# Final summation of the experts stage: more chunks summed on the tensor engine, warm-up matmuls before them, and per-chunk output stores

A Trainium2 kernel in raw Bass, reviewed for correctness before it was run.

## The reference

~~~python
import numpy as np
import jax
import jax.numpy as jnp
def _softmax(x, axis=-1):
    return jax.nn.softmax(x, axis=axis)
def _gelu(x):
    return jax.nn.gelu(x, approximate=True)
def _silu(x):
    return jax.nn.silu(x)
def _sigmoid(x):
    return jax.nn.sigmoid(x)
def _layernorm(x, axis=-1, eps=1e-05):
    m = jnp.mean(x, axis=axis, keepdims=True)
    v = jnp.var(x, axis=axis, keepdims=True)
    return (x - m) / jnp.sqrt(v + eps)
def _scatter_add(tgt, idx, src, axis=0):
    return tgt.at[idx].add(src)
def _segment_sum(src, seg, n):
    return jax.ops.segment_sum(src, seg, n)
kernel_name = 'mk_decoder_preln_d1_seqx_r4_e0352e'
def setup_inputs(seed: int=0):
    np.random.seed(seed)
    _w = jnp.asarray
    def _rec_inputs():
        import jax
        import jax.numpy as jnp
        _rk = jax.random.key(seed)
        x = -0.0002928 + 1 * jax.random.normal(jax.random.fold_in(_rk, 1), (4, 512, 256), jnp.float32)
        _lenS = 512 - jax.random.randint(jax.random.fold_in(_rk, 7), (4,), 0, max(1, 512 // 4) + 1, jnp.int32)
        _lenS2 = 1601 - jax.random.randint(jax.random.fold_in(_rk, 8), (4,), 0, max(1, 1601 // 4) + 1, jnp.int32)
        _ctx_1024P = jax.random.normal(jax.random.fold_in(_rk, 11), (4, 16, 256), jnp.float32)
        _ctx_1024c = jax.random.dirichlet(jax.random.fold_in(_rk, 511), 0.3 * jnp.ones((16,), jnp.float32), (4, 1601))
        _ctx_1024t = jnp.einsum('bsk,bkd->bsd', _ctx_1024c, _ctx_1024P)
        _ctx_1024t = _ctx_1024t * jax.lax.rsqrt(jnp.mean(jnp.square(_ctx_1024t)) + 1e-12) * 0.953939
        ctx_1024 = -1.39393e-06 + 0.999914 * (_ctx_1024t + 0.3 * jax.random.normal(jax.random.fold_in(_rk, 611), (4, 1601, 256), jnp.float32))
        return (x, ctx_1024)
    x, ctx_1024 = _rec_inputs()
    def _L0_attn_setup():
        import jax, jax.numpy as jnp
        import numpy as np
        N_HEADS = 16
        D_MODEL = 256
        D_HEAD = 64
        MAX_SEQ_LEN = 256
        def _pos_bias(rel_pos_bias, T):
            i = jnp.arange(T)[:, None]
            j = jnp.arange(T)[None, :]
            idx = jnp.clip(MAX_SEQ_LEN - 1 - (i - j), 0, MAX_SEQ_LEN - 1)
            bias = rel_pos_bias[:, idx]
            return jnp.where((j <= i)[None], bias, 0.0)
        key = jax.random.key(seed)
        ks = jax.random.split(key, 7)
        std = np.sqrt(2.0 / (D_MODEL + D_HEAD)).astype(np.float32)
        hd = N_HEADS * D_HEAD
        Wq = jax.random.normal(ks[0], (D_MODEL, hd), jnp.float32) * std
        Wk = jax.random.normal(ks[1], (D_MODEL, hd), jnp.float32) * std
        Wv = jax.random.normal(ks[2], (D_MODEL, hd), jnp.float32) * std
        Wo = jax.random.normal(ks[3], (hd, D_MODEL), jnp.float32) * (1.0 / np.sqrt(hd))
        bo = jnp.zeros((D_MODEL,), jnp.float32)
        rel_pos_bias = jax.random.normal(ks[4], (N_HEADS, MAX_SEQ_LEN), jnp.float32) * 0.02
        x = jax.random.normal(ks[5], (4, 256, D_MODEL), jnp.float32)
        return {'x': x, 'Wq': Wq, 'Wk': Wk, 'Wv': Wv, 'Wo': Wo, 'bo': bo, 'rel_pos_bias': rel_pos_bias}
    _L0_attn_all = _L0_attn_setup()
    _L0_attn_in = {k: v for k, v in _L0_attn_all.items() if k in ('Wq', 'Wk', 'Wv', 'Wo', 'bo', 'rel_pos_bias')}
    del _L0_attn_all
    def _L0_xattn_setup():
        import jax, jax.numpy as jnp
        import numpy as np
        DIM = 256
        H = 16
        DH = DIM // H
        EPS = 1.1920928955078125e-07
        def _rms_norm(t, gamma):
            var = jnp.mean(jnp.square(t), axis=-1, keepdims=True)
            return t * jax.lax.rsqrt(var + EPS) * gamma
        key = jax.random.key(seed)
        ks = jax.random.split(key, 6)
        b, n, m = (2, 512, 512)
        x = jax.random.normal(ks[0], (b, n, DIM), dtype=jnp.float32)
        c = jax.random.normal(ks[1], (b, m, DIM), dtype=jnp.float32)
        Wq = jax.random.normal(ks[2], (DIM, DIM), dtype=jnp.float32) * 0.02
        bq = jnp.zeros((DIM,), dtype=jnp.float32)
        Wkv = jax.random.normal(ks[3], (2 * DIM, DIM), dtype=jnp.float32) * 0.02
        bkv = jnp.zeros((2 * DIM,), dtype=jnp.float32)
        q_gamma = jnp.ones((DH,), dtype=jnp.float32)
        k_gamma = jnp.ones((DH,), dtype=jnp.float32)
        return {'x': x, 'c': c, 'Wq': Wq, 'bq': bq, 'Wkv': Wkv, 'bkv': bkv, 'q_gamma': q_gamma, 'k_gamma': k_gamma}
    _L0_xattn_all = _L0_xattn_setup()
    _L0_xattn_in = {k: v for k, v in _L0_xattn_all.items() if k in ('Wq', 'bq', 'Wkv', 'bkv', 'q_gamma', 'k_gamma')}
    del _L0_xattn_all
    def _L0_ffn_setup():
        import jax, jax.numpy as jnp
        import numpy as np
        B, S, H = (2, 512, 256)
        I = 128
        E_R, E_Z = (32, 8)
        E_T = E_R + E_Z
        K = 6
        SCALE = 2.5
        W_INIT = 0.02
        key = jax.random.key(seed)
        k0, k1, k2, k3 = jax.random.split(key, 4)
        return {'hidden_states': jax.random.normal(k0, (B, S, H), jnp.float32), 'classifier_weight': jax.random.normal(k1, (E_T, H), jnp.float32) * W_INIT, 'e_score_correction_bias': jnp.zeros((E_T,), jnp.float32), 'gate_up_proj': jax.random.normal(k2, (E_T, 2 * I, H), jnp.float32) * W_INIT, 'down_proj': jax.random.normal(k3, (E_R, H, I), jnp.float32) * W_INIT}
    _L0_ffn_all = _L0_ffn_setup()
    _L0_ffn_in = {k: v for k, v in _L0_ffn_all.items() if k in ('classifier_weight', 'e_score_correction_bias', 'gate_up_proj', 'down_proj')}
    del _L0_ffn_all
    return {'x': x, 'ctx_1024': ctx_1024, 'L0_attn_Wq': _L0_attn_in['Wq'], 'L0_attn_Wk': _L0_attn_in['Wk'], 'L0_attn_Wv': _L0_attn_in['Wv'], 'L0_attn_Wo': _L0_attn_in['Wo'], 'L0_attn_bo': _L0_attn_in['bo'], 'L0_attn_rel_pos_bias': _L0_attn_in['rel_pos_bias'], 'L0_xattn_Wq': _L0_xattn_in['Wq'], 'L0_xattn_bq': _L0_xattn_in['bq'], 'L0_xattn_Wkv': _L0_xattn_in['Wkv'], 'L0_xattn_bkv': _L0_xattn_in['bkv'], 'L0_xattn_q_gamma': _L0_xattn_in['q_gamma'], 'L0_xattn_k_gamma': _L0_xattn_in['k_gamma'], 'L0_ffn_classifier_weight': _L0_ffn_in['classifier_weight'], 'L0_ffn_e_score_correction_bias': _L0_ffn_in['e_score_correction_bias'], 'L0_ffn_gate_up_proj': _L0_ffn_in['gate_up_proj'], 'L0_ffn_down_proj': _L0_ffn_in['down_proj']}
def reference(x, ctx_1024, L0_attn_Wq, L0_attn_Wk, L0_attn_Wv, L0_attn_Wo, L0_attn_bo, L0_attn_rel_pos_bias, L0_xattn_Wq, L0_xattn_bq, L0_xattn_Wkv, L0_xattn_bkv, L0_xattn_q_gamma, L0_xattn_k_gamma, L0_ffn_classifier_weight, L0_ffn_e_score_correction_bias, L0_ffn_gate_up_proj, L0_ffn_down_proj):
    import jax
    import jax.numpy as jnp
    def _L0_attn_ref(x, Wq, Wk, Wv, Wo, bo, rel_pos_bias):
        import jax, jax.numpy as jnp
        import numpy as np
        N_HEADS = 16
        D_MODEL = 256
        D_HEAD = 64
        MAX_SEQ_LEN = 256
        def _pos_bias(rel_pos_bias, T):
            i = jnp.arange(T)[:, None]
            j = jnp.arange(T)[None, :]
            idx = jnp.clip(MAX_SEQ_LEN - 1 - (i - j), 0, MAX_SEQ_LEN - 1)
            bias = rel_pos_bias[:, idx]
            return jnp.where((j <= i)[None], bias, 0.0)
        B, T, _ = x.shape
        H, dh = (N_HEADS, D_HEAD)
        q = (x @ Wq).reshape(B, T, H, dh).transpose(0, 2, 1, 3)
        k = (x @ Wk).reshape(B, T, H, dh).transpose(0, 2, 1, 3)
        v = (x @ Wv).reshape(B, T, H, dh).transpose(0, 2, 1, 3)
        logits = jnp.einsum('bhqd,bhkd->bhqk', q, k)
        i = jnp.arange(T)[:, None]
        j = jnp.arange(T)[None, :]
        causal = jnp.where(j > i, -jnp.inf, 0.0)
        logits = logits + causal[None, None] + _pos_bias(rel_pos_bias, T)[None]
        logits = logits / dh
        probs = jax.nn.softmax(logits, axis=-1)
        out = jnp.einsum('bhqk,bhkd->bhqd', probs, v)
        out = out.transpose(0, 2, 1, 3).reshape(B, T, H * dh)
        return out @ Wo + bo
    def _L0_xattn_ref(x, c, Wq, bq, Wkv, bkv, q_gamma, k_gamma):
        import jax, jax.numpy as jnp
        import numpy as np
        DIM = 256
        H = 16
        DH = DIM // H
        EPS = 1.1920928955078125e-07
        def _rms_norm(t, gamma):
            var = jnp.mean(jnp.square(t), axis=-1, keepdims=True)
            return t * jax.lax.rsqrt(var + EPS) * gamma
        b, n, _ = x.shape
        m = c.shape[1]
        q = x @ Wq.T + bq
        q = q.reshape(b, n, H, DH).transpose(0, 2, 1, 3)
        kv = c @ Wkv.T + bkv
        kv = kv.reshape(b, m, H, DH, 2).transpose(0, 2, 1, 3, 4)
        k = kv[..., 0]
        v = kv[..., 1]
        q = _rms_norm(q, q_gamma)
        k = _rms_norm(k, k_gamma)
        scale = 1.0 / jnp.sqrt(jnp.asarray(DH, dtype=q.dtype))
        scores = jnp.einsum('bhnd,bhmd->bhnm', q, k) * scale
        attn = jax.nn.softmax(scores, axis=-1)
        out = jnp.einsum('bhnm,bhmd->bhnd', attn, v)
        out = out.transpose(0, 2, 1, 3).reshape(b, n, H * DH)
        return out
    def _L0_ffn_ref(hidden_states, classifier_weight, e_score_correction_bias, gate_up_proj, down_proj):
        import jax, jax.numpy as jnp
        import numpy as np
        B, S, H = (2, 512, 256)
        I = 128
        E_R, E_Z = (32, 8)
        E_T = E_R + E_Z
        K = 6
        SCALE = 2.5
        W_INIT = 0.02
        orig_shape = hidden_states.shape
        x = hidden_states.reshape(-1, H).astype(jnp.float32)
        T = x.shape[0]
        logits = x @ classifier_weight.T
        scores = jax.nn.softmax(logits, axis=-1)
        _, topk_idx = jax.lax.top_k(scores + e_score_correction_bias[None, :], K)
        topk_w = jnp.take_along_axis(scores, topk_idx, axis=1) * SCALE
        w_full = jnp.zeros((T, E_T), jnp.float32).at[jnp.arange(T)[:, None], topk_idx].add(topk_w)
        zero_w = w_full[:, E_R:].sum(axis=-1, keepdims=True)
        out0 = x * zero_w
        routed_w = w_full[:, :E_R].T
        def body(out, xs):
            Wgu, Wd, we = xs
            gate, up = jnp.split(x @ Wgu.T, 2, axis=-1)
            y = jax.nn.silu(gate) * up @ Wd.T
            return (out + we[:, None] * y, None)
        out, _ = jax.lax.scan(body, out0, (gate_up_proj[:E_R], down_proj, routed_w))
        return out.reshape(orig_shape).astype(hidden_states.dtype)
    x = x + _L0_attn_ref(_layernorm(x, axis=-1), L0_attn_Wq, L0_attn_Wk, L0_attn_Wv, L0_attn_Wo, L0_attn_bo, L0_attn_rel_pos_bias)
    x = x + _L0_xattn_ref(_layernorm(x, axis=-1), ctx_1024, L0_xattn_Wq, L0_xattn_bq, L0_xattn_Wkv, L0_xattn_bkv, L0_xattn_q_gamma, L0_xattn_k_gamma)
    x = x + _L0_ffn_ref(_layernorm(x, axis=-1), L0_ffn_classifier_weight, L0_ffn_e_score_correction_bias, L0_ffn_gate_up_proj, L0_ffn_down_proj)
    return x
_drawn_inputs = setup_inputs
def setup_inputs(seed=0):
    import zlib
    import numpy as np
    out = dict(_drawn_inputs(seed))
    spreads = {'L0_attn_bo': (0.0, 0.1),
     'L0_xattn_bq': (0.0, 0.488),
     'L0_xattn_bkv': (0.0, 0.1),
     'L0_xattn_q_gamma': (1.0, 0.6),
     'L0_xattn_k_gamma': (1.0, 0.6),
     'L0_ffn_e_score_correction_bias': (0.0, 0.1)}
    factors = {'L0_attn_rel_pos_bias': 200.0, 'L0_ffn_gate_up_proj': 8.0, 'L0_ffn_down_proj': 8.0}
    for name, (base, spread) in spreads.items():
        noise = np.random.default_rng([zlib.crc32(name.encode()), seed]).standard_normal(out[name].shape)
        drawn = base * np.exp(spread * noise) if base else spread * noise
        out[name] = jnp.asarray(drawn.astype(out[name].dtype))
    for name, factor in factors.items():
        out[name] = (out[name] * factor).astype(out[name].dtype)
    return out
~~~

## The kernel before

This version passed the check below.

Parts that the change does not touch are left out, as marked.

~~~python
import math
from collections import namedtuple
from contextlib import ExitStack
import concourse.bass as bass
from concourse import mybir
F32 = mybir.dt.float32
F32R = mybir.dt.float32r
I32 = mybir.dt.int32
ALU = mybir.AluOpType
ACT = mybir.ActivationFunctionType
AX = mybir.AxisListType
P = 128
B, T, D = 4, 512, 256
KD = D // P
TT = T // P
H = 16
DH = 64
PAIRS = H // 2
HD = H * DH
BIAS_LEN = 256
MASKED = -1.0e30
M_KEYS = 1601
XD = D // H
E_ROUTED, E_ALL, TOP_K, INTER = 32, 40, 6, 128
ROUTE_SCALE = 2.5
TILES = B * TT
LN_EPS = 1e-5
RMS_EPS = 1.1920928955078125e-07
RSQRT_MAGIC = 0x5F3759DF
REGION = B * T
N_TILES = TILES * TOP_K + E_ROUTED
IDLE = 1 + E_ROUTED * REGION
TRASH = IDLE + P
LANES = 4
SPARE = P
ROW = D + 3 * TOP_K
# ... lines 37 to 73 left out
def self_attention(nc, held, x, wq, wk, wv, wo, bo, bias_rev, ext_scratch, x1, rows, parts):
    STEPS = PAIRS * TT
    LAG_T = 2
    LAG_PV = 4
    SLOTS = 6
    SCORES = 3
    OUTS = PAIRS + 2
    BIAS_W = T + P
    NORM_X_AT = 12
    LOAD_X_AT = 15
    ADD_BO_AT = 20
    LOAD_XN_AT = 27
    LOADS_AT = STEPS * B - 5
    HALVES_AT = STEPS * B + 3
    NORM_AT = STEPS * B + 5
    FIRST = 26 - STEPS
    LAST = STEPS * B + LOAD_X_AT + 1
    CLEARED = E_ROUTED * B * T // P // (STEPS * B)
    PT_K = (TT - 1) * P
    PT_W = (TT - 1) * (PT_K + P) + P
    FILLS = {26: [("xt", 1, 0), ("xt", 1, 1)], 28: [("q", 1, 0)], 29: [("k", 1, 0)],
# ... lines 95 to 111 left out
    with ExitStack() as ctx:
        def sb(name, shape, dt=F32):
            return ctx.enter_context(nc.sbuf_tensor("sa_" + name, shape, dt))
        def bank(name):
            return ctx.enter_context(nc.psum_tensor("sa_" + name, [P, 512], F32))
        def sem(name):
            return held.enter_context(nc.semaphore("sa_" + name))
# ... lines 119 to 524 left out
        def finished(eng):
            eng.wait_ge(fill_psum, len(what))
            eng.wait_ge(fill_out, dve_out[-1])
            eng.wait_ge(x1_out, 16 * B)
# ... lines 529 to 532 left out
def cross_attention(nc, held, finished, psum_left, x1, ctx_t, wq_t, bq, wkv_t, bkv, q_gamma, k_gamma, x2, cls_t, score_bias, rows,
                    picked, sent):
    SAFE = 40.0
    ROWS = 2 * XD
    QUADS = H // 4
    KT = -(-M_KEYS // P)
    GROUPS = [(0, 4), (4, 8), (8, 12), (12, KT)]
    KB_OF = [0, 1, 0, 2]
    SLOTS = QUADS * KT
    LAG_PV = 2
    RING = 6
    TURNED = 3
    Q_RING = 6
    SPAN = 402
    SPAN_AT = [0, 400, 800, M_KEYS - SPAN]
    PLAN = [("kv", 0), ("kv", 1), ("kv", 2), ("kv", 3), ("o", 0), ("x", 0), ("x", 1), ("kv", 4),
# ... lines 549 to 553 left out
    RMS_AT = [4, 16, 23, 26]
    NORM_K_AT = [7, 8, 9, 10, 19, 20, 21, 22, 26, 27, 28, 29, 30]
    SPLIT_AFTER = 3
    CUTS = -(-KT // 2)
    CUT_AT = {4: 2, 6: 3, 12: 4, 17: 5, 21: 6}
    CUT_NEXT_AT = {31: 0, 33: 1}
    SQUARE_Q_AT = 10
    RMS_Q_AT = 11
    NORM_Q_AT = 14
    GAIN_Q_AT = 15
    CUT_Q_AT = [16, 29]
    LOAD_AT = {5: 4, 7: 5, 13: 6}
    LOAD_NEXT_AT = {18: 0, 22: 1, 32: 2, 34: 3}
    LOAD_X_AT = 15
    STORE_AT = 6
    NORM_X_AT = 44
    O_AT = 4
    PRO_BANKS = [6, 7, 0, 1, 2, 3, 4, 5]
    ROUTED = B - 1
    ROUTE = {(B - 2, 42): ("rx", 0, 0), (B - 2, 44): ("rx", 0, 1), (B - 2, 45): ("rl", 0, 0),
# ... lines 574 to 576 left out
    ROUTE_CONSTS_AT = (B - 2, 36)
    ROUTE_LOADS_AT = (B - 2, 30)
    ROUTE_LOAD_AT = {(B - 2, 30): 0, (B - 2, 32): 1, (B - 1, 16): 2}
    ROUTE_NORM_AT = {(B - 2, 38): 0, (B - 1, 1): 1, (B - 1, 17): 2}
    ROUTE_EXP_AT = {(B - 2, 48): 0, (B - 1, 12): 1, (B - 1, 28): 2}
    ROUTE_STORE_AT = {(B - 1, 5): 0, (B - 1, 20): 1, (B - 1, 36): 2}
    SEND_FROM = 2
    SEND_LAG = 3
    WEIGHTS_AT = (B - 1, 21)
    MORE_CONSTS_AT = (B - 2, 44)
    HUGE = 3.0e38
    FAR = 1.0e6
# ... lines 589 to 593 left out
    def slots_of(b):
        return range(O_AT + 1) if b == B else range(SLOTS)
    def step_of(b, s):
        if (b, s) in ROUTE:
# ... lines 598 to 607 left out
    for b in range(-1, B + 1):
        for s in slots_of(b):
# ... lines 610 to 614 left out
            kind = step_of(b, s)[0]
            f = len(fill_at)
            bank = PRO_BANKS[f % 8] if b < 0 else 7 - group % 2
            fill_at[b, s], bank_at[f], before[f] = f, bank, holder.get(bank)
            holder[bank] = f
            if kind in ("kt", "qt") or b < 0 and kind in ("x", "kv"):
                n_act += 1
            else:
                n_dve += 1
            act_out[f], dve_out[f] = n_act, n_dve
            if kind in ("kv", "kt", "x", "q", "qt"):
                prepared[b + 1] = f
    def fill_of(batch, kind, i):
        return fill_at[batch - 1, PLAN.index((kind, i))]
    with ExitStack() as ctx:
        def sb(name, shape, dt=F32):
            return ctx.enter_context(nc.sbuf_tensor("xa_" + name, shape, dt))
        def sem(name):
            return held.enter_context(nc.semaphore("xa_" + name))
# ... lines 634 to 707 left out
        banks = ctx.enter_context(nc.psum_tensor("xa_banks", [P, 8, 512], F32))
# ... lines 709 to 759 left out
        def sq_at(c):
            return 4 if c == KT - 1 else c % 4
        def cut_size(g):
            return min(M_KEYS - 2 * g * P, 2 * P)
# ... lines 764 to 787 left out
        def run_sync(sp, first_weights):
# ... lines 789 to 792 left out
            for b in range(-1, B + 1):
                nb = b + 1
                for s in slots_of(b):
# ... lines 796 to 812 left out
                    if (b, s) in ROUTE_LOAD_AT:
# ... lines 814 to 817 left out
                        elif r == 1:
                            sp.wait_ge(q_tok_ready, 2 * B)
                        else:
                            sp.wait_ge(xr_out, 16)
                        sp.dma_start(xr[r], x2[r].rearrange("(t p) d -> p t d", p=P)).then_inc(xr_in[r], 16)
# ... lines 823 to 829 left out
        def run_gpsimd(pool, more_consts):
# ... lines 831 to 866 left out
            def cut_q(batch, half):
                if half == 0:
                    pool.wait_ge(q_ready, batch + 1)
                else:
                    pool.wait_ge(prep_psum, fill_of(batch, "qt", 3) + 1)
                n = TT * H // 2
# ... lines 873 to 879 left out
            def numbered(dst, pattern, base, channel):
# ... lines 881 to 883 left out
                made = numbers[:, 0:n]
                if len(pattern) == 2:
                    made = made.rearrange("p (a b) -> p a b", b=pattern[1][1])
                chain.then_wait(pool.tensor_copy(dst, made))
# ... lines 888 to 921 left out
            for b in range(-1, B + 1):
                nb = b + 1
                for s in slots_of(b):
# ... lines 925 to 952 left out
                    if s in NORM_K_AT:
                        norm_k(nb, NORM_K_AT.index(s))
                    if s in CUT_NEXT_AT and nb + 1 < B:
                        cut(nb + 1, CUT_NEXT_AT[s])
# ... lines 957 to 966 left out
                    if s in CUT_Q_AT:
                        cut_q(nb, CUT_Q_AT.index(s))
            while sends < ROUTED * TT * TOP_K:
                send(sends)
                sends += 1
        def run_tensor(pe):
# ... lines 973 to 1042 left out
            def prepare(b, s):
# ... lines 1044 to 1067 left out
                elif kind == "rk":
                    last = rank(i, bank_at[f])
                else:
                    last = turn_heads((b * SLOTS + s) // KT - 1, bank_at[f])
                last.then_inc(prep_psum, 1)
            def scores(j, shifted):
# ... lines 1074 to 1078 left out
                if shifted:
                    parts.append(q_shift[:, g, :])
                for k, q in enumerate(parts):
                    for i in range(4):
                        rows = slice(ROWS * i, ROWS * (i + 1))
                        keys = (ones[rows, 0:m] if k == 2
                                else k_aug[b % 2][rows, g, c * P:c * P + m])
                        last = pe.matmul(banks[0:m, 2 * ((n + i // 2) % 3) + i % 2, :], keys, q[rows, :],
                                         start=(k == 0), stop=(k == len(parts) - 1))
                        if i % 2 == 1 and k == len(parts) - 1:
                            last.then_inc(s_psum, 1)
            def times_v(j):
# ... lines 1091 to 1156 left out
        def run_scalar(act):
# ... lines 1158 to 1163 left out
            def evacuate(b, s):
# ... lines 1165 to 1182 left out
                elif kind == "x":
                    act.activation(xt[:, i, :], banks[:, bank_at[f], :], ACT.Copy
                                   ).then_inc(prep_out_act, 1)
                else:
                    act.activation(q_aug[i % 2][:, (4 * nb + i // 2) % Q_RING, :],
                                   banks[:, bank_at[f], :], ACT.Copy).then_inc(prep_out_act, 1)
            def high_first(s):
# ... lines 1190 to 1218 left out
                if s in CUT_Q_AT:
                    half, n = CUT_Q_AT.index(s), TT * H // 2
                    if half == 0:
                        act.wait_ge(q_ready, 1)
                    else:
                        act.wait_ge(prep_psum, fill_of(0, "qt", 3) + 1)
                    act.activation(q_hi.rearrange("p t (h a d) -> p (t h) a d", a=2, d=XD),
                                   q_heads[:, half * n:(half + 1) * n, :].unsqueeze(2)
                                   .to_broadcast([P, n, 2, XD]), ACT.Copy).then_inc(q0_hi_done, 1)
            for b in range(-1, B):
                for s in slots_of(b):
                    if b < 0 and step_of(b, s) is not None and step_of(b, s)[0] == "kv":
                        evacuate(b, s)
                    if b < 0:
                        high_first(s)
                    for n in range(2 * (b * SLOTS + s), 2 * (b * SLOTS + s) + 2) if b >= 0 else ():
                        _, _, _, m = quad(n // 2)
                        act.wait_ge(s_psum, n + 1)
# ... lines 1237 to 1254 left out
        def first_norm(dve):
# ... lines 1256 to 1260 left out
            chain.then_wait(dve.tensor_tensor(gain[:], gammas[:, 0, :], gammas[:, 1, :], ALU.mult))
            chain.then_wait(dve.tensor_reduce(bound[:], gain[:], AX.X, ALU.max,
                                              apply_absolute_value=True))
            dve.tensor_scalar(unsafe[:], bound[:], SAFE / 4.0, None, ALU.is_gt)
            dve.tensor_scalar(gain[:], gain[:], float(XD) ** -0.5, None, ALU.mult
                              ).then_inc(gain_done, 1)
        def run_vector(dve):
            chain = Chain(dve, dve_chain)
            def newton(out, x, tmp, done=None):
# ... lines 1270 to 1274 left out
                if done is not None:
                    last.then_inc(done, 1)
                else:
                    chain.then_wait(last)
            def rms_part(part, squares, total, out, tmp, done):
# ... lines 1280 to 1283 left out
                elif part == 1:
                    chain.then_wait(dve.tensor_scalar(out.bitcast(I32), total.bitcast(I32), -0.5,
                                                      float(RSQRT_MAGIC), ALU.mult, ALU.add))
                    newton(out, total, tmp)
                else:
                    newton(out, total, tmp)
                    newton(out, total, tmp, done)
# ... lines 1291 to 1308 left out
            def pick(r, logits):
                chain.then_wait(dve.tensor_reduce(tmp[:], logits, AX.X, ALU.max))
                chain.then_wait(dve.tensor_tensor(picks, logits, tmp[:].unsqueeze(2).to_broadcast([P, TT, E_ALL]),
                                                  ALU.subtract))
                dve.memset(choice[:, :, E_ALL:], HUGE).then_inc(prep_out, 1)
                first = counted[r % 2][:, 0:E_ALL]
                if r == 0:
                    last = dve.memset(first.bitcast(F32), 0.0)
                else:
                    last = dve.tensor_copy(first, counted[1 - r % 2][:, TT * E_ALL:].bitcast(F32))
                last.then_inc(shifted, 1)
            def choose(r):
# ... lines 1321 to 1328 left out
                for t in range(TT):
                    last = dve.max(top[:, t, :], choice[:, t, :])
                chain.then_wait(last)
                for t in range(TT):
# ... lines 1333 to 1336 left out
                for t in range(TT):
# ... lines 1338 to 1340 left out
                    if t == TT - 1:
                        last.then_inc(mask_ready, 1)
                    else:
                        chain.then_wait(last)
                chain.then_wait(dve.scalar_tensor_tensor(out=weights, in0=mask.bitcast(F32), scalar=ROUTE_SCALE,
# ... lines 1346 to 1352 left out
            def pack(r, f, ranks):
# ... lines 1354 to 1359 left out
                for t in range(TT):
                    last = dve.max(six[:, t, :], place[:, t, :])
                chain.then_wait(last)
                chain.then_wait(dve.tensor_tensor(
# ... lines 1364 to 1371 left out
            def evacuate(b, s):
# ... lines 1373 to 1390 left out
                if kind == "kv":
# ... lines 1392 to 1394 left out
                    elif i % 4 == 0 and nb >= 1:
                        dve.wait_ge(k_tok_ready, (nb - 1) * KT + GROUPS[g + 2 if g == 0 else g][1])
                    dve.wait_ge(prep_psum, f + 1)
                    dve.tensor_tensor(kb[KB_OF[g]][0:m, i % 4, :], banks[0:m, bank, 0:D],
# ... lines 1399 to 1419 left out
                elif kind == "qt":
                    dve.tensor_copy(q_aug[i % 2][:, (4 * nb + i // 2) % Q_RING, :], banks[:, bank, :]
                                    ).then_inc(prep_out, 1)
                else:
                    group = (b * SLOTS + s) // KT - 1
                    heads = banks[:, bank, :].rearrange("p (t j d) -> p t j d", t=TT, j=4)
# ... lines 1426 to 1441 left out
            def shift(b):
                for n in range(2 * H * TT):
                    h, t, half = n // (2 * TT), n // 2 % TT, n % 2
                    dve.wait_ge(max_psum, 2 * H * TT * b + n + 1)
                    dve.tensor_reduce(maxima[:, h, t, half:half + 1],
                                      banks[:, 2 * (n % 2):2 * (n % 2) + 2, 0:SPAN],
                                      AX.XY, ALU.max).then_inc(max_ready, 1)
                dve.wait_ge(max_ready, 2 * H * TT * (b + 1))
                for t in range(TT):
                    dve.memset(k_tok[t % 2][:].bitcast(F32), 0.0).then_inc(shift_zeroed, 1)
                    dve.wait_ge(shift_zeroed, TT * b + t + 1)
                    dve.tensor_reduce(k_tok[t % 2][:, :, 0:1], maxima[:, :, t, :], AX.X, ALU.max,
                                      negate=True).then_inc(shift_tok_ready, 1)
                    dve.wait_ge(shift_psum, TT * b + t + 1)
# ... lines 1456 to 1458 left out
            def low_first(s):
# ... lines 1460 to 1474 left out
                if s in CUT_Q_AT:
                    half, n = CUT_Q_AT.index(s), TT * H // 2
                    dve.wait_ge(q0_hi_done, half + 1)
                    hi, lo = (q.rearrange("p t (h a d) -> p (t h) a d", a=2, d=XD)
# ... lines 1479 to 1484 left out
            for b in range(-1, B + 1):
# ... lines 1486 to 1491 left out
                for s in slots_of(b):
# ... lines 1493 to 1505 left out
                    if nb >= B:
                        continue
                    for g, at in enumerate(RMS_AT):
                        if 0 <= s - at < 3:
                            rms_k(nb, g, s - at)
# ... lines 1511 to 1533 left out
def experts(nc, held, kept, sent, x2, gate_up_p, down_p, rows, parts, picked, out):
    SENTINELS = 2
    LAST = B - 1
    HUGE = 3.0e38
    FAR = 1.0e6
    TO_TILES = 1.5 * 2 ** 23 * P
    ZEROS = 16
    X_RING = 6
    T_RING = 3
    H_RING = 3
    W_RING = 3
    Y_RING = 16
    SCATTERS = 8
    SUM_LOADS = TILES // 2
    EARLY = 40
    AHEAD = 2
    SENT_BEFORE = LAST * TT * TOP_K
    ALONE = 12
    TOKENS_AT = {56: 0, 72: 1, 88: 2}
    FIRST_WEIGHTS = 22
    EARLY_STEPS = 24
    SKIPS = {"x": 4096, "to_send": 4608 + 288 + 14 * D * 4 - TILES * D * 4}
    CHUNK = 2
    CLOSED = 104
    LANE_OF = [t % LANES if t < CLOSED else 1 + (t - CLOSED) % (LANES - 1) for t in range(N_TILES)]
    BEFORE_IN_LANE = [max((n for n in range(t) if LANE_OF[n] == LANE_OF[t]), default=None) for t in range(N_TILES)]
    LAST_IN_FIRST = max(t for t in range(N_TILES) if LANE_OF[t] == 0)
    FIRST_LANE_AT = {112: 0, 115: 1, 118: 2, 121: 3}
    SUMS_PE = [1, 4]
    SUM_ORDER = [0, 2, 1, 3, 5, 4, 6, 7]
    with ExitStack() as ctx:
        def sb(name, shape, dt=F32):
            return ctx.enter_context(nc.sbuf_tensor("mo_" + name, shape, dt))
        def skip(name, n=None):
            sb("skip_" + name, [P, (SKIPS[name] if n is None else n) // 4])
        def sem(name):
            return held.enter_context(nc.semaphore("mo_" + name))
        scores = sb("scores", [P, TT, E_ALL])
        ident = sb("ident", [P, P])
        ones = sb("ones", [P, P])
        ones_r = sb("ones_r", [P, P], F32R)
        earlier = sb("earlier", [P, P])
        earlier_r = sb("earlier_r", [P, P], F32R)
        numbers = sb("numbers", [P, E_ROUTED * TILES], I32)
        region_at = sb("region_at", [P, E_ALL])
        trash_at = sb("trash_at", [P, TT, TOP_K])
        spare_no = sb("spare_no", [P, TT, TOP_K])
        tile_no = sb("tile_no", [P, 1])
        spare_at = sb("spare_at", [P, N_TILES])
        is_late = sb("is_late", [P, 1])
        late_rows = sb("late_rows", [P, 1])
        caps = sb("caps", [P, 2])
        first_row = sb("first_row", [P, 2])
        skip("end_consts", 2432)
        skip("x")
        packed = sb("packed", [P, TT, ROW])
        xt = sb("xt", [P, KD, T])
# ... lines 1591 to 1632 left out
        DOWN_AT = E_ROUTED * KD * 2 * INTER
        acc = sb("acc", [P, TT * LAST, D])
        xs_t = [sb(f"xs_t{i}", [P, KD, P]) for i in range(T_RING)]
        silu = [sb(f"silu{i}", [P, P]) for i in range(2)]
# ... lines 1637 to 1640 left out
        hits = sb("hits", [P, 2, 2, TOP_K])
        own_x = kept.x_sb
        banks = ctx.enter_context(nc.psum_tensor("mo_banks", [P, 8, 512], F32))
        acc_in = sem("acc_in")
# ... lines 1645 to 1676 left out
        parts_in = [sem(f"parts_in{i}") for i in range(SUM_LOADS)]
        out_ready = sem("out_ready")
        sum_psum = sem("sum_psum")
        out_done = sem("out_done")
        meta = packed[:, :, D:].rearrange("p t (a k) -> p t a k", k=TOP_K)
        def tokens(c):
            t = CHUNK * c
            chunk = own_x[:, t - TT * LAST:t - TT * LAST + CHUNK, :] if t >= TT * LAST else acc[:, t:t + CHUNK, :]
            return chunk.rearrange("p t d -> p (t d)")
        def part(c, lane, n=1):
            at = (c * (LANES - 1) + lane - 1) * CHUNK * D
            return w_all[:, at:at + n * CHUNK * D]
        def load_weights(sp, lo, hi):
            at, n = lo * KD * 2 * INTER, (hi - lo) * KD * 2 * INTER
# ... lines 1691 to 1700 left out
        def run_sync(sp):
# ... lines 1702 to 1708 left out
            sp.wait_ge(sent[0], 16 * SENT_BEFORE)
            sp.wait_ge(steer_ready, 1)
            for t in range(N_TILES):
                if t == EARLY:
                    sp.wait_ge(sent[1], 16 * TT * TOP_K)
                if t in TOKENS_AT:
                    b = TOKENS_AT[t]
                    sp.dma_start(acc[:, TT * b:TT * (b + 1), :], x2[b].rearrange("(t p) d -> p t d", p=P)
                                 ).then_inc(acc_in, 16)
                if t in FIRST_LANE_AT:
                    b = FIRST_LANE_AT[t]
                    if b == 0:
                        tile_landed(sp, LAST_IN_FIRST)
                    sp.dma_start(first_lane[:, TT * b:TT * (b + 1), :].rearrange("p t d -> p (t d)"),
                                 lane_rows(0)[:, TT * b * D:TT * (b + 1) * D]).then_inc(lane_in, 16)
                if t >= X_RING:
                    sp.wait_ge(t_psum, t - X_RING + 1)
                    sp.wait_ge(own_ready, t - X_RING + 1)
                at = sp.value_load(steer[0:1, t:t + 1], min_val=1, max_val=IDLE)
                sp.dma_start(xs[:, t % X_RING, :], rows[bass.ds(at, P), :]).then_inc(xs_in[t % X_RING], 16)
            for i in range(SCATTERS):
                sp.wait_ge(y_sent[i], 16 * (N_TILES // SCATTERS))
            for c in range(TILES // CHUNK):
                for lane in range(1, LANES):
                    sp.dma_start(part(c, lane), lane_rows(lane)[:, c * CHUNK * D:(c + 1) * CHUNK * D]
                                 ).then_inc(parts_in[c], 16)
            out_v = out.rearrange("b (t p) d -> p (b t) d", p=P)
            for b in range(B):
                sp.wait_ge(out_ready, 1 + max(SUM_ORDER.index(c) for c in range(TT * (b + 1) // CHUNK)))
                sp.dma_start(out_v[:, TT * b:TT * (b + 1), :],
                             own_x[:] if b == LAST else acc[:, TT * b:TT * (b + 1), :]).then_inc(out_done, 16)
            sp.wait_ge(out_done, 16 * B)
        def more_consts(pool):
            chain = Chain(pool, pool_chain)
            def numbered(dst, pattern, base, channel):
                n = math.prod(count for _, count in pattern)
                chain.then_wait(pool.iota(numbers[:, 0:n], pattern=pattern, base=base,
                                          channel_multiplier=channel))
                made = numbers[:, 0:n]
                if len(pattern) == 2:
                    made = made.rearrange("p (a b) -> p a b", b=pattern[1][1])
                chain.then_wait(pool.tensor_copy(dst, made))
            chain.then_wait(pool.memset(ident[:], 0.0))
            chain.then_wait(pool.affine_select(out=ident[:], in_=ident[:], compare_op=ALU.not_equal,
                                               fill=1.0, base=0, pattern=[[-1, P]], channel_multiplier=1))
            pool.memset(ones[:], 1.0).then_inc(const_ready, 1)
            pool.wait_ge(const_ready, 1)
            chain.then_wait(pool.tensor_copy(ones_r[:], ones[:]))
            chain.then_wait(pool.affine_select(out=earlier[:], in_=ones[:], compare_op=ALU.is_gt, fill=0.0,
                                               base=0, pattern=[[1, P]], channel_multiplier=-1))
            chain.then_wait(pool.tensor_copy(earlier_r[:], earlier[:]))
            chain.then_wait(pool.memset(region_at[:, E_ROUTED:], FAR))
            numbered(region_at[:, 0:E_ROUTED], [[REGION, E_ROUTED]], 1, 0)
            numbered(trash_at[:], [[P * TOP_K, TT], [P, TOP_K]], TRASH + TT * LAST * TOP_K * P, 1)
            numbered(spare_no[:], [[1, TT], [0, TOP_K]], SPARE + TT * LAST, TILES)
            numbered(tile_no[:], [[0, 1]], 0, 1)
            numbered(spare_at[:], [[0, N_TILES]], 0, 1)
            chain.then_wait(pool.tensor_scalar(is_late[:], tile_no[:], float(EARLY), None, ALU.is_ge))
            pool.tensor_scalar(late_rows[:], is_late[:], -float(P), None, ALU.mult)
# ... lines 1768 to 1832 left out
        def run_tensor(pe):
            def keep_busy(n):
                for _ in range(n):
                    pe.matmul(banks[:, 3, 0:P], ident[:], ident[:], start=True, stop=True)
# ... lines 1837 to 1843 left out
            last.then_inc(early_psum, 1)
            keep_busy(3)
            kept.through(pe)
            for c in range(KD):
                for t in range(TT):
                    last = pe.transpose(banks[:, c, t * P:(t + 1) * P], own_x[:, t, c * P:(c + 1) * P], ident[:])
                last.then_inc(xt_psum, 1)
            keep_busy(2)
            pe.wait_ge(xt_out, KD)
            for t in range(TT):
# ... lines 1854 to 1856 left out
            last.then_inc(lg_psum, 1)
            keep_busy(20)
            pe.wait_ge(early_ready, 2)
            pe.wait_ge(mask_ready, 1)
# ... lines 1861 to 1868 left out
            pe.matmul(banks[:, 6, 0:TT * E_ALL], ones_r[:], counted[:].rearrange("p t e -> p (t e)"),
                      start=False, stop=True).then_inc(rank_psum, 1)
            keep_busy(8)
            pe.wait_ge(diag_ready, 1)
            pe.matmul(banks[:, 5, 0:2 * N_TILES], ones[:], diag[:].rearrange("p a t -> p (a t)"),
                      start=True, stop=True).then_inc(diag_psum, 1)
            keep_busy(16)
            pe.wait_ge(steer_ready, 1)
            pe.wait_ge(w_in, 16 * 5)
# ... lines 1878 to 1889 left out
                    pe.wait_ge(h_ready, t - 1)
                for half in range(2):
                    for c in range(KD):
                        at = c * 2 * INTER + half * INTER
                        last = pe.matmul(banks[:, 2 + t % 2, half * P:(half + 1) * P],
                                         gu[t % W_RING][:, at:at + INTER], xs_t[t % T_RING][:, c, :],
                                         start=(c == 0), stop=(c == KD - 1))
                last.then_inc(gu_psum, 1)
            def back(t, e):
                pe.wait_ge(h_ready, t + 1)
                if t >= 2:
                    pe.wait_ge(y_ready, t - 1)
                pe.matmul(banks[:, 4 + t % 2, 0:D], hidden_t[t % H_RING][:],
                          w_all[:, bass.ds(e * D + DOWN_AT, D)],
                          start=True, stop=True).then_inc(y_psum, 1)
            chosen = []
            for t in range(AHEAD):
                turn_rows(t)
            for t in range(N_TILES + 2):
                if t < N_TILES:
                    chosen.append(pe.value_load(steer[0:1, N_TILES + t:N_TILES + t + 1],
                                                min_val=0, max_val=E_ROUTED - 1))
                    if t + AHEAD < N_TILES:
                        turn_rows(t + AHEAD)
                    front(t)
                if t >= 2:
                    back(t - 2, chosen[t - 2])
            for n, c in enumerate(SUMS_PE):
                parts_landed(pe, c)
                if n >= 2:
                    pe.wait_ge(out_ready, SUM_ORDER.index(SUMS_PE[n - 2]) + 1)
                for lane in range(1, LANES):
                    last = pe.matmul(banks[:, n % 2, 0:CHUNK * D], ident[:], part(c, lane),
                                     start=(lane == 1), stop=(lane == LANES - 1))
                last.then_inc(sum_psum, 1)
        def run_scalar(act):
            act.wait_ge(early_psum, 1)
            act.activation(counts[:], banks[:, 2, 0:E_ROUTED], ACT.Copy).then_inc(early_out, 1)
            for c in range(KD):
                act.wait_ge(xt_psum, c + 1)
                act.activation(xt[:, c, :], banks[:, c, :], ACT.Copy).then_inc(xt_out, 1)
            act.wait_ge(shifted, 1)
            act.activation(scores[:], scores[:], ACT.Exp).then_inc(exp_ready, 1)
            act.wait_ge(const_ready, 2)
            act.activation(silu[0][:, 0:1], ident[:, 0:1], ACT.Silu)
            def copy_rows(t):
                act.wait_ge(t_psum, t + 1)
                if t >= T_RING:
                    act.wait_ge(gu_psum, t - T_RING + 1)
                act.activation(xs_t[t % T_RING][:].rearrange("p c n -> p (c n)"), banks[:, t % 2, 0:KD * P],
                               ACT.Copy).then_inc(t_out, 1)
            def copy_weights(t):
                e = act.value_load(steer[0:1, N_TILES + t:N_TILES + t + 1], min_val=0, max_val=E_ROUTED - 1)
                if t >= W_RING:
                    act.wait_ge(gu_psum, t - W_RING + 1)
                act.activation(gu[t % W_RING][:], w_all[:, bass.ds(e * (KD * 2 * INTER), KD * 2 * INTER)], ACT.Copy
                               ).then_inc(gu_ready, 1)
            act.wait_ge(steer_ready, 1)
# ... lines 1948 to 1959 left out
        def run_vector(dve):
            chain = Chain(dve, dve_chain)
            def normalise(t):
                return dve.tensor_scalar(packed[:, t, 0:D], own_x[:, t, :], mean_var[:, t, 0:1], rstd[:, t:t + 1],
                                         ALU.subtract, ALU.mult)
            kept.through(dve)
            kept.stored(dve)
            for t in range(TT):
                last = dve.bn_stats(stats[:, t, :], own_x[:, t, :])
            chain.then_wait(last)
            for t in range(TT):
# ... lines 1971 to 1979 left out
            chain.then_wait(dve.tensor_tensor(scores[:], logits, class_mean[:], ALU.subtract))
            chain.then_wait(dve.tensor_reduce(row_max[:], scores[:], AX.X, ALU.max))
            chain.then_wait(dve.tensor_tensor(scores[:], scores[:], row_max[:].unsqueeze(2)
                                              .to_broadcast([P, TT, E_ALL]), ALU.subtract))
# ... lines 1984 to 1995 left out
            for t in range(TT):
                last = dve.max(top[:, t, :], choice[:, t, :])
            chain.then_wait(last)
            for t in range(TT):
# ... lines 2000 to 2047 left out
            for t in range(TT):
                last = dve.max(six[:, t, :], place[:, t, :])
            chain.then_wait(last)
            chain.then_wait(dve.tensor_tensor(
# ... lines 2052 to 2058 left out
            def owned(t):
# ... lines 2060 to 2068 left out
                chain.then_wait(dve.tensor_reduce(own[:, t:t + 2, :], hits[:], AX.X, ALU.add))
                dve.tensor_tensor(dest[:, t:t + 2], own[:, t:t + 2, 1], spare_at[:, t:t + 2], ALU.max
                                  ).then_inc(own_ready, 2)
            def gate(t):
# ... lines 2073 to 2080 left out
                    tile_landed(dve, t - Y_RING)
                dve.tensor_scalar(y[t % Y_RING][:], banks[:, 4 + t % 2, 0:D], own[:, t, 0:1], None, ALU.mult
                                  ).then_inc(y_ready, 1)
            for t in range(N_TILES):
                if t % 2 == 0:
                    owned(t)
                gate(t)
                if t >= 2:
                    weigh(t - 2)
            weigh(N_TILES - 2)
            weigh(N_TILES - 1)
            chain.then_wait(dve.tensor_reduce(zero_w[:], weights[:, :, E_ROUTED:], AX.X, ALU.add))
            for t in range(TT):
                last = dve.scalar_tensor_tensor(out=own_x[:, t, :], in0=packed[:, t, 0:D],
                                                scalar=zero_w[:, t:t + 1], in1=own_x[:, t, :],
                                                op0=ALU.mult, op1=ALU.add)
            chain.then_wait(last)
            dve.wait_ge(acc_in, 16 * LAST)
            dve.wait_ge(lane_in, 16 * B)
            for b in range(B):
                held = own_x[:] if b == LAST else acc[:, TT * b:TT * (b + 1), :]
                last = dve.tensor_tensor(held, held, first_lane[:, TT * b:TT * (b + 1), :], ALU.add)
            chain.then_wait(last)
            for c in SUM_ORDER:
                if c in SUMS_PE:
                    n = SUMS_PE.index(c)
                    dve.wait_ge(sum_psum, n + 1)
                    dve.tensor_tensor(tokens(c), banks[:, n % 2, 0:CHUNK * D], tokens(c), ALU.add
                                      ).then_inc(out_ready, 1)
                    continue
                parts_landed(dve, c)
                chain.then_wait(dve.tensor_tensor(part(c, 1), part(c, 1), part(c, 2), ALU.add))
                chain.then_wait(dve.tensor_tensor(tokens(c), tokens(c), part(c, 3), ALU.add))
                dve.tensor_tensor(tokens(c), tokens(c), part(c, 1), ALU.add).then_inc(out_ready, 1)
        return Programs(run_sync, run_gpsimd, run_tensor, run_scalar, run_vector), first_weights, more_consts
def decoder_layer(nc, x, ctx_t, wq, wk, wv, wo, bo, bias_rev, xwq_t, xbq, xwkv_t, xbkv, q_gamma,
                  k_gamma, cls_t, score_bias, gate_up_p, down_p, out):
    ext_scratch = nc.dram_tensor("extended_bias", (H, T + P), F32).ap()
    x1 = nc.dram_tensor("x1", (B, T, D), F32).ap()
    x2 = nc.dram_tensor("x2", (B, T, D), F32).ap()
    rows = nc.dram_tensor("rows", (TRASH + TILES * TOP_K * P, ROW), F32).ap()
    parts = [nc.dram_tensor(f"parts{i}", (SPARE + B * T, D), F32).ap() for i in range(LANES)]
    with nc.sbuf_tensor("picked", [P, E_ALL], F32R) as picked, nc.semaphore("sent0") as sent0, \
            nc.semaphore("sent1") as sent1:
        layers(nc, x, wq, wk, wv, wo, bo, bias_rev, ext_scratch, x1, rows, parts, ctx_t, xwq_t, xbq, xwkv_t,
               xbkv, q_gamma, k_gamma, x2, cls_t, score_bias, picked, (sent0, sent1), gate_up_p, down_p, out)
def layers(nc, x, wq, wk, wv, wo, bo, bias_rev, ext_scratch, x1, rows, parts, ctx_t, xwq_t, xbq, xwkv_t,
           xbkv, q_gamma, k_gamma, x2, cls_t, score_bias, picked, sent, gate_up_p, down_p, out):
    with ExitStack() as held:
        own, weights_used, finished, psum_left = self_attention(
            nc, held, x, wq, wk, wv, wo, bo, bias_rev, ext_scratch, x1, rows, parts)
        cross, first_loads, first_halves, first_norm, kept = cross_attention(
            nc, held, finished, psum_left, x1, ctx_t, xwq_t, xbq, xwkv_t, xbkv, q_gamma, k_gamma, x2, cls_t,
            score_bias, rows, picked, sent)
        mixed, first_weights, more_consts = experts(
# ... lines 2136 to 2162 left out
def kernel(**inputs):
# ... lines 2164 to 2192 left out
    args = [nc.dram_tensor(k, v.shape, mybir.dt.from_np(v.dtype), kind="ExternalInput").ap()
            for k, v in arrays.items()]
    out = nc.dram_tensor("out", (B, T, D), F32, kind="ExternalOutput").ap()
# ... lines 2196 to 2199 left out
~~~

## The change

The tail of the experts stage adds three lanes of partial results to each two-tile chunk of tokens. This version gives TensorE four of the eight chunks instead of two and uses a separate PSUM bank for each, so that it need not wait for VectorE between sums. A run of filler matmuls keeps the array's clock up until the lanes land. Each chunk is stored as soon as it is finished, rather than a whole batch at a time.

~~~diff
--- before.py
+++ after.py
@@ -1558,10 +1558,11 @@
     LANE_OF = [t % LANES if t < CLOSED else 1 + (t - CLOSED) % (LANES - 1) for t in range(N_TILES)]
     BEFORE_IN_LANE = [max((n for n in range(t) if LANE_OF[n] == LANE_OF[t]), default=None) for t in range(N_TILES)]
     LAST_IN_FIRST = max(t for t in range(N_TILES) if LANE_OF[t] == 0)
     FIRST_LANE_AT = {112: 0, 115: 1, 118: 2, 121: 3}
-    SUMS_PE = [1, 4]
-    SUM_ORDER = [0, 2, 1, 3, 5, 4, 6, 7]
+    BEFORE_SUMS = 56
+    SUMS_PE = [1, 3, 5, 6]
+    SUM_ORDER = [0, 2, 1, 4, 3, 5, 7, 6]
     with ExitStack() as ctx:
         def sb(name, shape, dt=F32):
             return ctx.enter_context(nc.sbuf_tensor("mo_" + name, shape, dt))
         def skip(name, n=None):
@@ -1732,13 +1733,13 @@
                 for lane in range(1, LANES):
                     sp.dma_start(part(c, lane), lane_rows(lane)[:, c * CHUNK * D:(c + 1) * CHUNK * D]
                                  ).then_inc(parts_in[c], 16)
             out_v = out.rearrange("b (t p) d -> p (b t) d", p=P)
-            for b in range(B):
-                sp.wait_ge(out_ready, 1 + max(SUM_ORDER.index(c) for c in range(TT * (b + 1) // CHUNK)))
-                sp.dma_start(out_v[:, TT * b:TT * (b + 1), :],
-                             own_x[:] if b == LAST else acc[:, TT * b:TT * (b + 1), :]).then_inc(out_done, 16)
-            sp.wait_ge(out_done, 16 * B)
+            for n, c in enumerate(SUM_ORDER):
+                sp.wait_ge(out_ready, n + 1)
+                sp.dma_start(out_v[:, CHUNK * c:CHUNK * (c + 1), :],
+                             tokens(c).rearrange("p (t d) -> p t d", d=D)).then_inc(out_done, 16)
+            sp.wait_ge(out_done, 16 * len(SUM_ORDER))
         def more_consts(pool):
             chain = Chain(pool, pool_chain)
             def numbered(dst, pattern, base, channel):
                 n = math.prod(count for _, count in pattern)
@@ -1913,12 +1914,11 @@
                         turn_rows(t + AHEAD)
                     front(t)
                 if t >= 2:
                     back(t - 2, chosen[t - 2])
+            keep_busy(BEFORE_SUMS)
             for n, c in enumerate(SUMS_PE):
                 parts_landed(pe, c)
-                if n >= 2:
-                    pe.wait_ge(out_ready, SUM_ORDER.index(SUMS_PE[n - 2]) + 1)
                 for lane in range(1, LANES):
                     last = pe.matmul(banks[:, n % 2, 0:CHUNK * D], ident[:], part(c, lane),
                                      start=(lane == 1), stop=(lane == LANES - 1))
                 last.then_inc(sum_psum, 1)
@@ -2104,9 +2104,9 @@
             for c in SUM_ORDER:
                 if c in SUMS_PE:
                     n = SUMS_PE.index(c)
                     dve.wait_ge(sum_psum, n + 1)
-                    dve.tensor_tensor(tokens(c), banks[:, n % 2, 0:CHUNK * D], tokens(c), ALU.add
+                    dve.tensor_tensor(tokens(c), banks[:, n, 0:CHUNK * D], tokens(c), ALU.add
                                       ).then_inc(out_ready, 1)
                     continue
                 parts_landed(dve, c)
                 chain.then_wait(dve.tensor_tensor(part(c, 1), part(c, 1), part(c, 2), ALU.add))
~~~

## The check

The check is the build for the chip, then a run in the instruction-level simulator with its race detector on. The run must end, and the outputs must be finite and agree with the reference within bounds. The ways it can end:

A. it passes
B. a data race: two accesses to the same memory (SBUF, PSUM or DRAM) that nothing orders, a PSUM bank conflict among them
C. a semaphore race: a wait that different increments can meet, or an increment or clear that is not ordered with a wait and can change what the wait sees
D. deadlock or hang: instructions wait on each other for ever, whether the build finds the cycle, the simulator stops, or the run times out
E. NaN or inf turns up in an output or on the way
F. wrong values: finite, but they differ from the reference by more than the check allows
G. a read of memory that was never written or still holds another tile's data, or an access out of bounds
H. the build refuses the kernel: no space, an operand or instruction that the hardware rules do not allow, or a check of the builder such as low-precision accumulation
I. the chip stops the program with an error

## The review, before the run

**PSUM banks of the sums (least trusted).** The writer is TensorE, still with `last = pe.matmul(banks[:, n % 2, 0:CHUNK * D], ident[:], part(c, lane), ...`. The reader is VectorE, now with `banks[:, n, 0:CHUNK * D]`. With `SUMS_PE = [1, 3, 5, 6]` the two sides are:

| n | chunk | TensorE writes | VectorE reads |
|---|---|---|---|
| 0 | 1 | bank 0 | bank 0 |
| 1 | 3 | bank 1 | bank 1 |
| 2 | 5 | bank 0 | bank 2 |
| 3 | 6 | bank 1 | bank 3 |

The old guard `if n >= 2: pe.wait_ge(out_ready, ...)` is gone. It would be unnecessary with four banks, but the writer still uses two.

For n = 2, TensorE's only remaining wait is `parts_landed(pe, 5)`, which concerns DMAs. SP issues all the part loads in one loop with no wait on VectorE between chunks, so nothing indirect comes from there.

VectorE reads bank 0 for chunk 1 after `dve.wait_ge(sum_psum, 1)`. That orders the read after the n = 0 write only. Nothing orders the n = 2 write, with `start=(lane == 1)`, after that read. Bank 1 has the same pair: the n = 3 write against the n = 1 read.

Timing probably hides the overlap. Each chunk brings 3 × 256 KiB, roughly 2 µs of DMA, so chunk 5 lands after about 13 µs while VectorE may read bank 0 near 9 µs. A detector that goes by semaphore order reports the pair anyway.

**Values, if the race went unreported.** For chunk 5 VectorE reads bank 2. Its columns 0:256 hold gate/up results of tile 126, and in the visible code no experts matmul writes columns 256:512. For chunk 6 it reads bank 3, where `keep_busy` left an identity product in columns 0:128. Both chunks would be taken from banks without their sums, and the upper columns hold old contents. These reads come after `sum_psum` reaches 3 and 4, so they follow the unordered n = 2 write in time.

**Filler matmuls.** `keep_busy(BEFORE_SUMS)` writes bank 3, columns 0:128. The last expert result there is tile 127's (2 + 127 % 2 = 3). `back(127)` has already waited for `h_ready` 128, which the gate step raises after consuming that bank. This looks ordered, though the gate's lines are not shown. VectorE's later read of bank 3 waits for `sum_psum` 4, after the fillers.

**First use of banks 0 and 1.** They held turned rows, copied out by ScalarE. The path through `front` and `back` is unchanged from the passing version.

**Semaphore counts.** `sum_psum` rises four times. VectorE meets TensorE's chunks in `SUM_ORDER` as 1, 3, 5, 6, the same order as `SUMS_PE`, so its waits are 1, 2, 3, 4. `out_ready` rises once per chunk, eight times, all from VectorE in `SUM_ORDER`. SP waits for n + 1 over the same list. `out_done` gets 8 × 16 = 128, and the final wait is `16 * len(SUM_ORDER)` = 128. TensorE does not wait for VectorE between sums, so no cycle exists.

**Stores.** `tokens(c).rearrange("p (t d) -> p t d", d=D)` is [P, 2, 256] and matches `out_v[:, CHUNK * c:CHUNK * (c + 1), :]`. Chunks 6 and 7 map to `own_x` (t = 12 and 14, at or above 12), the others to `acc`. The eight stores cover all 16 tiles once. Each follows the final add to its chunk, and no later add touches it.

**SBUF parts.** VectorE overwrites `part(c, 1)` only for chunks 0, 2, 4 and 7. TensorE reads parts of 1, 3, 5 and 6. These regions are disjoint.

**Build and numerics.** A 512-column fp32 output fills one bank exactly. Shapes and dtypes of the sums are those of the passing version, and summing through the identity was already in use.

Everything closes except the bank index. The write and read sides disagree, and the wait that would make two banks safe for four sums has been removed.

Chances: A 2%, B 88%, C 1%, D 1%, E 1%, F 4%, G 2%, H 1%, I 0%.

Forecast: B

## The result

The version failed with a data race.

~~~text
PsumBankConflict: PSUM bank conflict (core 0): PE WRITE(mo_banks) and the earlier DVE READ(mo_banks) both use PSUM bank 0, partitions 0-31, and nothing orders them: the earlier instruction is DVE instruction #2297 and engine PE is only synchronized with DVE instructions through #2281. Two engines may not access one 2048-byte PSUM bank within the same 32-partition quadrant at the same time, reads included and whether or not their bytes overlap (here partitions 0-127 on DVE and 0-127 on PE): the bank is one single-ported RAM per partition and the hardware does not arbitrate. On trn2 the NEFF runs to completion and NRT reports TRAINIUM_NC_ERROR_TYPE_PSUM_COLLISION (NRT_EXEC_COMPLETED_WITH_ERR, code 1004), a colliding read can return corrupted data and a colliding Activation or DVE write is mostly dropped; measured for every pairing of a PE write, an Activation read or write and a DVE read or write in one block, clean across quadrants and across banks. Order the two with a semaphore wait, or put them on different banks. (neuron-cc's scheduler fences such pairs, in a pass concourse does not run; Tile serializes the accesses to each PSUM bank.)
Prior Instruction I-36412 : DVE TensorTensor wait:S[mo_sum_psum]>=1 out=[dt.float32@mo_acc_set+512:[[3072, 128], [1, 512]]] in=[dt.float32@mo_banks_set:[[4096, 128], [1, 512]], dt.float32@mo_acc_set+512:[[3072, 128], [1, 512]]] op=AluOpType.add  update:S[mo_out_ready]++1
Current Instruction I-24947 :  PE Matmult wait:S[mo_parts_in5]>=48 out=[dt.float32@mo_banks_set:[[4096, 128], [1, 512]]] in=[dt.float32@mo_w_all_set+7680:[[24576, 128], [1, 512]], dt.float32@mo_ident_set:[[128, 128], [1, 128]]] start_tensor_calc=True stop_tensor_calc=False tile_size=(128, 128) tile_position=(0, 0) 
~~~

## The repair

A later version passed the same check. Against the failing version:

~~~diff
--- before.py
+++ after.py
@@ -1913,19 +1913,19 @@
                     if t + AHEAD < N_TILES:
                         turn_rows(t + AHEAD)
                     front(t)
                 if t >= 2:
                     back(t - 2, chosen[t - 2])
             keep_busy(BEFORE_SUMS)
             for n, c in enumerate(SUMS_PE):
                 parts_landed(pe, c)
                 for lane in range(1, LANES):
-                    last = pe.matmul(banks[:, n % 2, 0:CHUNK * D], ident[:], part(c, lane),
+                    last = pe.matmul(banks[:, n, 0:CHUNK * D], ident[:], part(c, lane),
                                      start=(lane == 1), stop=(lane == LANES - 1))
                 last.then_inc(sum_psum, 1)
         def run_scalar(act):
             act.wait_ge(early_psum, 1)
             act.activation(counts[:], banks[:, 2, 0:E_ROUTED], ACT.Copy).then_inc(early_out, 1)
             for c in range(KD):
                 act.wait_ge(xt_psum, c + 1)
                 act.activation(xt[:, c, :], banks[:, c, :], ACT.Copy).then_inc(xt_out, 1)
             act.wait_ge(shifted, 1)
~~~

## Why

**The fault.** The change moved VectorE to one bank per sum: `dve.tensor_tensor(tokens(c), banks[:, n, 0:CHUNK * D], ...`. It also removed TensorE's guard `if n >= 2:` with `pe.wait_ge(out_ready, SUM_ORDER.index(SUMS_PE[n - 2]) + 1)`. TensorE's matmul kept `banks[:, n % 2, 0:CHUNK * D]`, so it still alternates between two banks while nothing makes it wait for their reader.

Two instructions meet in the message.

- The earlier one is a VectorE add that waits for `S[mo_sum_psum]>=1`, reads `mo_banks_set` at offset 0 and writes `mo_acc_set+512`. Chunk 1 starts at token tile 2, and 2 × 256 = 512, so this is n = 0 reading bank 0.
- The current one is a TensorE matmul that waits for `S[mo_parts_in5]>=48`, with `mo_w_all_set+7680` as an input. For chunk 5, lane 1, `part` gives (5 × 3 + 0) × 2 × 256 = 7680. This is n = 2, and 2 % 2 = 0, so it writes bank 0 again.

TensorE's only new wait at n = 2 is for the DMAs of chunk 5. SP issues those in a loop that waits for no VectorE sum. TensorE's knowledge of VectorE therefore stops at #2281, while the read is #2297. The same arithmetic leaves n = 3 against n = 1 in bank 1. The tool stopped before reporting that pair.

The index mismatch is also a value error. VectorE would take chunk 5 from bank 2 and chunk 6 from bank 3, where no sum was written. The run ended at the conflict, so the values were not shown.

**The repair.** Its one changed line replaces `n % 2` with `n` in the matmul. TensorE now writes banks 0, 1, 2 and 3, each for one sum, and VectorE reads the same bank after `dve.wait_ge(sum_psum, n + 1)`. No bank is written again after its sum has been read, so the deleted wait is not needed.

This cures both the race and the mismatched read, and the repaired version passed the check. That pass also covers the first uses of banks 2 and 3 after the expert matmuls and `keep_busy(BEFORE_SUMS)`.

Restoring the deleted wait instead would order the bank 0 and bank 1 pairs. VectorE would still read chunks 5 and 6 from banks without their sums, so it would be no cure (not run).

**Not involved.** The new `SUM_ORDER`, the per-chunk stores, the `out_done` count of 128 and the filler matmuls are all unchanged in the passing version.

**Not settled.** Neither the identity of VectorE instruction #2281 nor what the mismatched reads would do without the race detector is shown.

## On a chip

Yes: by the code alone, VectorE would add stale bank contents into chunks 5 and 6 whatever the timing. If the unordered write and read did overlap, the Trainium skill's page "PSUM — Partial Sum Buffer" says that the hardware does not arbitrate, the run ends with status 1004, and a colliding read mostly returns wrong data. Whether they would overlap in time is not shown.

## The review in hindsight

The review was right. The deciding step was the table that put TensorE's `banks[:, n % 2, ...]` beside VectorE's `banks[:, n, ...]` for all four values of n, together with the search for any wait left at n = 2. That search closed the indirect path too: "SP issues all the part loads in one loop with no wait on VectorE between chunks". The pair it named, the n = 2 write against the read of chunk 1 in bank 0, is the pair the tool reported.

It also separated the race from the value error and gave the reason the race would come first. Its microsecond figures are estimates (not run). The tool did name the VectorE read as the earlier of the two, which agrees with their order.

## What to carry to other kernels

When a ring of PSUM banks is widened so that a back-pressure wait can be dropped, check that the writer's index and the reader's index both changed. Tabulate the bank of each side for every trip. If the writer still reuses a bank and nothing else orders that write after the earlier read, the dropped wait was load-bearing, even when DMA arrival times seem to keep the two engines apart. If the two indices differ, the reader also takes the wrong data, so restoring the wait alone is not a cure.
